# A change to a kernel

A Trainium2 kernel in raw Bass. Each change is traced through the code before it is run; then its result is given, and at the end why.

## The inputs

From the reference program:

~~~python
kernel_name = 'mk_perceiver_d2_seqx_r4_42bd12'
~~~

The reference program's inputs, by name, type and shape:

~~~text
x: float32 [1, 128, 256]
ctx_1024: float32 [1, 12544, 256]
mask_SxS_bc0: bool [128, 128]
L0_xattn_Wq: float32 [256, 256]
L0_xattn_Wk: float32 [256, 256]
L0_xattn_Wv: float32 [256, 256]
L0_xattn_hist_W: float32 [256, 512]
L0_xattn_hist_b: float32 [512]
L0_xattn_hist_ln_g: float32 [512]
L0_xattn_hist_ln_b: float32 [512]
L0_xattn_ctx_W1: float32 [512, 128]
L0_xattn_ctx_b1: float32 [128]
L0_xattn_ctx_W2: float32 [128, 1]
L0_xattn_ctx_b2: float32 [1]
L0_xattn_kg_W1: float32 [512, 256]
L0_xattn_kg_b1: float32 [256]
L0_xattn_kg_ln_g: float32 [256]
L0_xattn_kg_ln_b: float32 [256]
L0_xattn_kg_W2: float32 [256, 144]
L0_xattn_kg_b2: float32 [144]
L0_xattn_proj_W: float32 [256, 256]
L0_xattn_proj_b: float32 [256]
L0_attn_Wh: float32 [256, 256]
L0_attn_bh: float32 [256]
L0_attn_Wq: float32 [256, 256]
L0_attn_bq: float32 [256]
L0_attn_Wk: float32 [256, 256]
L0_attn_bk: float32 [256]
L0_attn_Wv: float32 [256, 256]
L0_attn_bv: float32 [256]
L0_attn_beta: float32 [256]
L0_attn_ln_w: float32 [256]
L0_attn_ln_b: float32 [256]
L0_attn_Wo: float32 [256, 256]
L0_attn_bo: float32 [256]
L0_ffn_Wg: float32 [16, 256]
L0_ffn_We_gate: float32 [16, 128, 256]
L0_ffn_We_up: float32 [16, 128, 256]
L0_ffn_We_down: float32 [16, 256, 128]
L0_ffn_Ws_gate: float32 [512, 256]
L0_ffn_Ws_up: float32 [512, 256]
L0_ffn_Ws_down: float32 [256, 512]
L0_ffn_Wsg: float32 [1, 256]
L1_xattn_Wq: float32 [256, 256]
L1_xattn_bq: float32 [256]
L1_xattn_Wo: float32 [256, 256]
L1_xattn_bo: float32 [256]
L1_attn_w_qkvff: float32 [1280, 256]
L1_attn_w_gated: float32 [256, 256]
L1_attn_b_gated: float32 [256]
L1_attn_w_proj: float32 [256, 256]
L1_attn_b_proj: float32 [256]
L1_attn_gn_w: float32 [256]
L1_attn_gn_b: float32 [256]
L1_attn_w_ff: float32 [256, 512]
L1_attn_rms_w: float32 [256]
L1_ffn_U1: float32 [256, 64]
L1_ffn_V1: float32 [64, 1024]
L1_ffn_b1: float32 [1024]
L1_ffn_U2: float32 [1024, 64]
L1_ffn_V2: float32 [64, 256]
L1_ffn_b2: float32 [256]
~~~

## The kernel

This version passes the check below. Parts that the changes do not touch are left out, as marked.

~~~python
from contextlib import ExitStack
import numpy as np
import concourse.bass as bass
from concourse import mybir
F32 = mybir.dt.float32
F32R = mybir.dt.float32r
U8 = mybir.dt.uint8
U32 = mybir.dt.uint32
ALU = mybir.AluOpType
ACT = mybir.ActivationFunctionType
AX_X = mybir.AxisListType.X
P = 128
T = 128
D = 256
KD = D // P
H = 16
HD = D // H
S = 12544
# ... lines 19 to 21 left out
CH = 256
NCH = S // CH
HB = CH // 2
PW = 2 * CH
NP = -(-NCH // 2)
GC = 8
GP = GC // 2
GW = GC * CH
# ... lines 30 to 35 stand in the diff
SUM_AT, MAX_COL, N_STAT = 2 * CT, 2 * CT + 1, 2 * CT + 2
QH = 4
QUARTERS = H // QH
BAND_ROWS = 2 * T
ROW_TOKENS = D // HD
NG = H // 2
VW = HD + 1
TILES = S // P
UT = 4
UK = UT * P
EU = -(-TILES // UT)
# ... lines 47 to 50 left out
LEAD = 3
NPB = 6
VT = 8
VG = -(-TILES // VT)
# ... lines 55 to 63 left out
        self.sem, self.names, self.at = sem, names.split(), 0
    def done(self, ins, name):
        assert self.names[self.at] == name, (self.names[self.at], name)
        self.at += 1
        ins.then_inc(self.sem, 1)
    def wait(self, eng, name):
        eng.wait_ge(self.sem, self.names.index(name) + 1)
def wait_at(eng, sem, value):
    if isinstance(value, int) and value <= 0:
        return
    eng.wait_ge(sem, value)
# ... lines 75 to 90 left out
def step_plan():
    steps, placed, turned = [], EU + LEAD, 1
# ... lines 93 to 102 left out
    at, out = 0, {}
    for name, width in parts:
# ... lines 105 to 113 left out
ACT_STEPS = """
g_w xT1 kT0 v0 kg_h kern_e
prob0_0 prob0_1 prob0_2 prob0_3 kq1
e_gate s_gate_e silu0 silu1 silu2 silu3 silu4 ffT gate1 hT"""
POOL_STEPS = """
half_power v_ones rstd1 rstd_kg rstd2 rstd_att rstd3 rstd4 rstd5 rms5 gn_rstd rstd6"""
DVE_STEPS = """
hist_constants hist_weights x_parts mask var1 xn1 g_shift cc_wide history_done q_blocks0 var_kg kg_n att0_0 att0_1
kg_hT att0_2 att0_3 kern_shift kernels s_max0 s_max1 probT0 s_max2 probT1 s_max3
probT2 probT3 o0 o0T x1 var2 xn2 xT2 v1
kv_blocks var_att gated1 gT x2 var3 xn3 xT3 g_neg hid0 hid1 mixed0 hid2 mixed1 hid3 mixed2 hid4 mixed3 x3 var4
xn4 xT4 q4_parts q_max q_stack o1 o1T x5 var5 xn5 xT5 ss5 xr xrT rot k_blocks5 scoreT0 scoreT1 scoreT2
scoreT3 gn_var y5n yT x5b var6 xn6 xT6 pT qT2 x6"""
CONST_COLS, N_CONST = pack_columns([
    ("ident", P), ("same_head", P), ("flip", P), ("sel_high", 4 * P), ("sel_low", 4 * P),
    ("iota", E)])
HIST_COLS, N_HIST = pack_columns([
# ... lines 131 to 142 left out
FFN_PIECES = 4
FFN_PIECE = N_FFN // FFN_PIECES
XW_COLS, N_XW = pack_columns([("x_w", KD * D), ("x_b", KD)])
# ... lines 146 to 154 left out
        at, width = CONST_COLS[name]
# ... lines 156 to 190 left out
def build_kernel(nc, k_scratch, v_scratch, ones_scratch, band_scratch, ctx_t, x_in, mask_in, mask_flip_in, const_in, hist_in, l0_in, rows0_in, xw_in, x_bo_in, x_o_in, l1_in, rows1_in, v_in,
                 tables_in, out):
    with ExitStack() as outer:
        def sem(name):
            return outer.enter_context(nc.semaphore(name))
        def sb(name, shape, dt=F32, scope=outer):
            return scope.enter_context(nc.sbuf_tensor(name, shape, dt))
        bank = outer.enter_context(nc.psum_tensor("bank", [P, 8, 512], F32))
# ... lines 199 to 203 left out
        ones = sb("ones", [P, 1])
        half_power = sb("half_power", [P, 2])
# ... lines 206 to 209 left out
        x_wts = sb("x_wts", [P, N_XW])
        zeros = sb("zeros", [P, H * BAND_ROWS * 3 // P])
        def part(tile, cols, name, k=None):
            at, width = cols[name]
            view = tile[:, at:at + width]
            return view if k is None else view.rearrange("p (k n) -> p k n", k=k)
        ident = part(const, CONST_COLS, "ident")
# ... lines 217 to 241 left out
        w2_wide = sb("w2_wide", [P, P], scope=la)
# ... lines 243 to 245 left out
        square = sb("square", [P, CT, CH], scope=la)
# ... lines 247 to 253 left out
        hidden = sb("hidden", [P, PW], scope=la)
        logits = sb("logits", [P, 2, GW], scope=la)
        pair_max = sb("pair_max", [P, 2, GP], scope=la)
        x_high = sb("x_high", [P, KD, D], F32R, scope=la)
# ... lines 258 to 264 stand in the diff
        hw_W = sb("hw_W", [P, KD * C2], scope=raw)
# ... lines 266 to 270 left out
        rows0 = sb("rows0", [1, N_ROWS0], scope=ab)
# ... lines 272 to 277 left out
        bands = sb("bands", [P, H, T, 3], scope=lb)
# ... lines 279 to 283 left out
        kern = sb("kern", [P, H, 9], scope=lb)
# ... lines 285 to 291 left out
        k_sig = sb("k_sig", [P, D], scope=lc)
# ... lines 293 to 298 left out
        att1 = sb("att1", [P, D], scope=lc)
        gT = sb("gT", [P, KD, T], scope=lc)
# ... lines 301 to 316 left out
        le = ExitStack()
# ... lines 318 to 323 left out
        neg_max = sb("neg_max", [P, 2, 32], F32R, scope=le)
        o_part = sb("o_part", [P, NG, T], scope=le)
# ... lines 326 to 338 stand in the diff
        v_w = sb("v_w", [64, N_V], scope=lh)
        rows1 = sb("rows1", [1, N_ROWS1], scope=lh)
# ... lines 341 to 346 stand in the diff
        sq = sb("sq", [P, D], scope=lf)
# ... lines 348 to 365 left out
        v_hist = {name: part(hw, HIST_COLS, name) for name in HIST_COLS}
# ... lines 367 to 374 left out
        dve_s = Steps(sem("dve_steps"), DVE_STEPS)
        act_s = Steps(sem("act_steps"), ACT_STEPS)
        pool_s = Steps(sem("pool_steps"), POOL_STEPS)
        h_loaded = [sem("h_loaded0"), sem("h_loaded1")]
        h_high, h_low, h_proj, h_sq = sem("h_high"), sem("h_low"), sem("h_proj"), sem("h_sq")
        h_add2, h_add1, h_ms, h_ve, h_rs = sem("h_add2"), sem("h_add1"), sem("h_ms"), sem("h_ve"), sem("h_rs")
        h_bc, h_rw, h_nm, h_eh = sem("h_bc"), sem("h_rw"), sem("h_nm"), sem("h_eh")
        h_w1, h_hid, h_w2, h_lg = sem("h_w1"), sem("h_hid"), sem("h_w2"), sem("h_lg")
        h_gm, h_p, h_ws = sem("h_gm"), sem("h_p"), sem("h_ws")
# ... lines 384 to 390 left out
        def pieces_of(group):
            lo, hi = GROUPS[group]
            at, width = lo % GC * CH, (hi - lo) * CH
            return [(part, c, at + part * GW // 2, min(GW // 2, width - part * GW // 2))
# ... lines 395 to 400 stand in the diff
        c_kp, c_kf, c_kh, c_kl = sem("c_kp"), sem("c_kf"), sem("c_kh"), sem("c_kl")
        c_vt, c_vc = sem("c_vt"), sem("c_vc")
        k_stored = [sem("k_stored0"), sem("k_stored1")]
        v_stored = [sem("v_stored0"), sem("v_stored1")]
        c_stack = [[sem(f"c_stack{b}{c}") for c in range(CHUNKS)] for b in range(2)]
        c_vals = [sem("c_vals0"), sem("c_vals1")]
        c_max, c_red, c_hm, c_nt = sem("c_max"), sem("c_red"), sem("c_hm"), sem("c_nt")
        c_sc, c_exp, c_wt = sem("c_sc"), sem("c_exp"), sem("c_wt")
# ... lines 409 to 414 stand in the diff
        exp_at, turn_at = {}, {}
# ... lines 416 to 423 left out
        def _(sp):
# ... lines 425 to 427 left out
            hist_src = ctx_t.rearrange("(k p) s -> p k s", p=P)
            def load_chunk(n):
                wait_at(sp, h_low, n - 1)
                sp.dma_start(hc_raw[:, n % 2], hist_src[:, :, n * CH:(n + 1) * CH]).then_inc(h_loaded[n % 2], 16)
            k_out = k_scratch.rearrange("w (m p) s -> w p m s", p=P)
            def store_keys(n):
                sp.wait_ge(c_kl, n + 1)
                cols = slice(n * CH, (n + 1) * CH)
# ... lines 436 to 453 stand in the diff
                    sp.dma_start(mask_bytes[:, 0], mask_in).then_inc(ld_mask, 16)
                    sp.dma_start(mask_bytes[:, 1], mask_flip_in).then_inc(ld_mask, 16)
                    sp.dma_start(rows_kg[:, :], rows0_in[:, 0:N_KG_ROWS]).then_inc(ld_kg, 16)
                    pool_s.wait(sp, "v_ones")
                    sp.dma_start(ones_scratch.rearrange("a (p k) -> (a p) k", k=TILES), ones_tile[:, :]).then_inc(c_ones, 16)
                    sp.dma_start(band_scratch.rearrange("h r j -> (h r j)").rearrange("(p k) -> p k", p=P),
                                 zeros[:, :]).then_inc(band_zeros, 16)
                if n % 6 == 5 and n // 6 - 1 in range(L0_PIECES):
# ... lines 462 to 486 stand in the diff
                    sp.wait_ge(c_sc, exp_at[EU * (s - 2) + ((c + 1) * CHUNK - 1) // UK][0] + 1)
                for at, which in ((0, 0), (HD, 1), (2 * HD + 1, 0)):
                    for hh in range(2):
                        row = 2 * HD * s + HD * hh
                        sp.dma_start(k_stack[s % 2][64 * hh + at:64 * hh + at + HD, cols].bitcast(F32),
                                     k_scratch[which, row:row + HD, cols]).then_inc(c_stack[s % 2][c], 16)
            def load_values(s):
                if s >= 2:
                    sp.wait_ge(c_wt, EU * (s - 1))
                sp.dma_start(vals[:, s % 2, :, 0:TILES * VW],
                             v_scratch[2 * s:2 * s + 2].rearrange("h p c -> p h c")).then_inc(c_vals[s % 2], 16)
# ... lines 498 to 500 left out
                    sp.dma_start(k_stack[b][row:row + 1, :].bitcast(F32), ones_scratch).then_inc(c_fill[b], 16)
# ... lines 502 to 510 stand in the diff
                load_keys(1, c)
# ... lines 512 to 517 left out
            sp.dma_start(x_o[:, :, :], x_o_in.rearrange("(k d) n -> d k n", d=HD)).then_inc(ld_xo, 16)
# ... lines 519 to 527 left out
        def _(pe):
            def product(out_ap, pairs):
                for n, (lhs, rhs) in enumerate(pairs):
                    last = nc.tensor.matmul(out_ap, lhs, rhs, start=(n == 0), stop=(n == len(pairs) - 1))
                return last
# ... lines 533 to 562 left out
            def weight_hidden(i, part_of):
                gb, at, width = i // GP % 2, i % GP * PW, pair_width(i)
# ... lines 565 to 567 left out
                if part_of == 0 and NP - 3 <= i < NP - 1:
                    pe.wait_ge(h_nm, CT * (NCH - 1))
                if part_of == 0 and i == NP - 1:
                    pe.wait_ge(h_hid, NP - 3)
# ... lines 572 to 576 left out
            def weight_logit(i):
# ... lines 578 to 584 stand in the diff
                wait_at(pe, c_vc, n)
                for m in range(KD):
                    cols = slice(m * P, (m + 1) * P)
                    last = product(bank[:, 7, m * CH:(m + 1) * CH],
                                   [(w[:, k, cols], v[:, b, k]) for k in range(KD)
                                    for w, v in ((x_high, hc_high), (x_low, hc_high), (x_high, hc_low))])
                last.then_inc(c_kp, 1)
            def values_turn(n):
                pe.wait_ge(c_kf, n + 1)
                for t in range(2):
                    for m in range(KD):
                        last = nc.tensor.transpose(bank[:, 7, t * D + m * P:t * D + (m + 1) * P],
                                                   k_full[:, n % 2, m, t * P:(t + 1) * P], ident)
                last.then_inc(c_vt, 1)
            dve_s.wait(pe, "x_parts")
            for n in range(NCH):
# ... lines 601 to 606 stand in the diff
                    spread_rstd(n - 1)
                if n % 2 == 1 and 0 <= (n - 7) // 2:
# ... lines 609 to 615 stand in the diff
            weight_hidden(NP - 3, 1)
            weight_logit(NP - 4)
# ... lines 618 to 628 stand in the diff
                    last = nc.tensor.transpose(bank[:, at, k * P:(k + 1) * P], src[:, k * P:(k + 1) * P], ident)
                pe_s.done(last, name_out)
            def bias(rows, cols, name, lo=0, width=None):
                at, n = cols[name]
                width = n if width is None else width
                return (ones_row[0:1, :], rows[0:1, at + lo:at + lo + width])
# ... lines 635 to 646 stand in the diff
            pe_s.done(product(bank[:, 0, 0:D], [(cc_wide[:, c], kg1[:, c]) for c in range(CT)]
                              + [bias(rows_kg, L0_ROWS, "kg_b1")]), "kg1")
# ... lines 649 to 658 left out
            for k in range(KD):
                last = nc.tensor.transpose(bank[:, 0, k * P:(k + 1) * P], kg_h[:, k * P:(k + 1) * P], ident)
            pe_s.done(last, "kg_t")
# ... lines 662 to 667 stand in the diff
                for hh in range(QH):
                    last = product(bank[:, 1 + b, hh * T:(hh + 1) * T],
# ... lines 670 to 700 left out
            dve_s.wait(pe, "o0T")
# ... lines 702 to 707 stand in the diff
            product(bank[:, 2, :], [(xT[:, k], kvh[:, k, 0:2 * D]) for k in range(KD)]
                    + [bias(rows0, L0_ROWS, "a_kvh", 0, 2 * D)])
            product(bank[:, 3, 0:D], [(xT[:, k], kvh[:, k, 2 * D:3 * D]) for k in range(KD)]
                    + [bias(rows0, L0_ROWS, "a_kvh", 2 * D, D)])
            for m in range(KD):
# ... lines 713 to 736 stand in the diff
            pe_s.done(product(bank[:, 1, 0:E + 1], [(xT[:, k], wg[:, k]) for k in range(KD)]), "gates")
            gate, up = part(wf, FFN_COLS, "gate", KD), part(wf, FFN_COLS, "up", KD)
# ... lines 739 to 750 left out
            def contract(r):
# ... lines 752 to 757 stand in the diff
                                                down[:, r * ER + n], start=True, stop=True)
# ... lines 759 to 762 left out
            pe.wait_ge(ld_ffn, 16 * FFN_PIECES)
# ... lines 764 to 923 left out
        def _(act):
            own = [0]
            def link(ins):
                own[0] += 1
                ins.then_inc(act_own, 1)
                act.wait_ge(act_own, own[0])
            A = nc.scalar.activation
            act.wait_ge(ld_hist, 32)
            act.wait_ge(ld_xw, 16)
            xb = part(x_wts, XW_COLS, "x_b")
            dve_s.wait(act, "hist_weights")
# ... lines 935 to 941 stand in the diff
                act.wait_ge(h_w1, i + 1)
                wait_at(act, h_w2, i)
                A(hidden[:, 0:width], bank[:, w1_bank(i), 0:width], ACT.Gelu, bias=v_hist["b1"]).then_inc(h_hid, 1)
            def features(i, c):
                group, at, width = i // GP, i % GP * PW, pair_width(i)
                if at % (GW // 2) == 0 and group >= 2:
                    act.wait_ge(h_ws, 2 * CT * (group - 2) + CT * (at // (GW // 2)) + c + 1)
                act.wait_ge(h_nm, CT * min(2 * i + 1, NCH - 1) + c + 1)
                A(eh[:, group % 2, c, at:at + width], normed[:, i % 2, c, 0:width], ACT.Gelu,
                  bias=v_hist["beta"][:, c:c + 1], scale=v_hist["g"][:, c:c + 1]).then_inc(h_eh, 1)
            def squares(n, half):
# ... lines 953 to 955 left out
                for c in (2 * half, 2 * half + 1):
                    ins = A(square[:, c, :], bank[:, 2 * (n % 2) + half, (c % 2) * CH:(c % 2 + 1) * CH], ACT.Square,
                            bias=b_centered[:, c:c + 1])
# ... lines 959 to 963 left out
            def weights(group):
                lo, hi = GROUPS[group]
                gb, cols = lo // GC % 2, slice(lo % GC * CH, (lo % GC + hi - lo) * CH)
# ... lines 967 to 970 left out
            def keys_full(n):
                act.wait_ge(c_kp, n + 1)
                wait_at(act, c_vt, n - 1)
                wait_at(act, c_kl, n - 1)
                for m in range(KD):
                    ins = A(k_full[:, n % 2, m, :], bank[:, 7, m * CH:(m + 1) * CH], ACT.Identity, bias=xb[:, m:m + 1])
                ins.then_inc(c_kf, 1)
            def values_copy(n):
                group, at = divmod(2 * n, VT)
                act.wait_ge(c_vt, n + 1)
                if at == 0:
                    wait_at(act, v_stored[group % 2], 16 * (group // 2))
                if n == 0:
                    pool_s.wait(act, "v_ones")
                A(vst[:, group % 2, :, at:at + 2, 0:HD].rearrange("p h t d -> p t h d"),
                  bank[:, 7, :].rearrange("p (t h d) -> p t h d", t=2, h=H), ACT.Copy).then_inc(c_vc, 1)
            high_part(0)
            high_part(1)
            def group_before(n):
                group = (n - GC - 7) // GC
# ... lines 991 to 995 left out
                    features(i, 2 * second + 1)
# ... lines 997 to 1009 stand in the diff
                    feature_pair(n - 1)
                if group_before(n) is not None:
# ... lines 1012 to 1017 stand in the diff
            feature_pair(NCH + 1)
# ... lines 1019 to 1035 stand in the diff
            act_s.done(A(v0[:, :], bank[:, 3, 0:D], ACT.Copy), "v0")
            dve_s.wait(act, "kg_n")
# ... lines 1038 to 1055 stand in the diff
            for r in range(E // ER + 1):
                pe_s.wait(act, f"expand{r}")
# ... lines 1058 to 1061 left out
            def maxima_row(s):
# ... lines 1063 to 1066 left out
                for hh in range(2):
                    row = 64 * hh + MAX_ROW
                    ins = A(q_stack[row:row + 1, s, :], bank[row:row + 1, at, 0:T], ACT.Copy)
                ins.then_inc(c_exp, 1)
            def exponentials(e):
                n, at = exp_at[e]
                width = T * len(unit_tiles(e % EU))
# ... lines 1074 to 1105 left out
        def _(pool):
# ... lines 1107 to 1116 left out
            pool_s.done(nc.gpsimd.memset(ones_tile[:, :], 1.0), "v_ones")
            def low_part(n, b):
                pool.wait_ge(h_high, n + 1)
                wait_at(pool, h_ws, n - 2 * GC)
                TT(hc_low[:, b], hc_raw[:, b], hc_high[:, b].bitcast(F32), ALU.subtract).then_inc(h_low, 1)
            def deviation(n):
                pool.wait_ge(h_ve, n + 1)
                wait_at(pool, h_bc, n)
                TT(h_rstd[:, :], h_var[:, :], half_power[:, 0:1].broadcast_to([P, 2]), ALU.pow).then_inc(h_rs, 1)
# ... lines 1126 to 1129 left out
            for m in range(NCH + 2):
                if 0 <= m - 2:
                    deviation(m - 2)
                if m < NCH:
# ... lines 1134 to 1143 stand in the diff
            power("gn_var", "gn_rstd", gn[:, 2, :], gn[:, 1, :])
            power("var6", "rstd6", rstd[:, :], var_eps[:, :])
        @block.vector
        def _(dve):
            V = nc.vector
            own = [0]
            def link(ins):
                own[0] += 1
                ins.then_inc(dve_own, 1)
                dve.wait_ge(dve_own, own[0])
            def done(ins, name):
                dve_s.done(ins, name)
                dve_s.wait(dve, name)
# ... lines 1157 to 1176 left out
            def keys_parts(n):
                b = n % 2
                dve.wait_ge(c_kf, n + 1)
                wait_at(dve, k_stored[b], 32 * (n // 2))
                V.tensor_copy(k_high[:, b], k_full[:, b]).then_inc(c_kh, 1)
                dve.wait_ge(c_kh, n + 1)
                V.tensor_tensor(k_low[:, b], k_full[:, b], k_high[:, b].bitcast(F32), ALU.subtract).then_inc(c_kl, 1)
# ... lines 1184 to 1188 left out
            def add_squares(n):
# ... lines 1190 to 1194 left out
                V.scalar_tensor_tensor(out=square1[:, :], in0=square2[:, 0, :], scalar=C2 * LN_EPS / P,
                                       in1=square2[:, 1, :], op0=ALU.add, op1=ALU.add).then_inc(h_add1, 1)
            def normalise(n, half):
                b, at = n % 2, n % 2 * CH
                dve.wait_ge(h_rw, n + 1)
                for c in (2 * half, 2 * half + 1):
                    wait_at(dve, h_eh, CT * (n // 2 - 2) + c + 1)
                    V.scalar_tensor_tensor(out=normed[:, n // 2 % 2, c, at:at + CH],
                                           in0=bank[:, 2 * b + half, (c % 2) * CH:(c % 2 + 1) * CH],
                                           scalar=b_centered[:, c:c + 1], in1=rstd_wide[:, :],
                                           op0=ALU.add, op1=ALU.mult).then_inc(h_nm, 1)
            def logit(i):
                group, at, width = group_of(i), i % GP * PW, pair_width(i)
                gb = i // GP % 2
                dve.wait_ge(h_w2, i + 1)
# ... lines 1210 to 1216 stand in the diff
                    V.tensor_reduce(group_stats[:, group, MAX_COL:MAX_COL + 1],
                                    pair_max[:, gb, pairs_of(group)[0] % GP:i % GP + 1], AX_X,
                                    ALU.max, negate=True).then_inc(h_gm, 1)
            def weighted_sum(group, half, c, lo, width):
                gb = GROUPS[group][0] // GC % 2
                dve.wait_ge(h_p, group + 1)
                part_of = eh[:, gb, c, lo:lo + width]
                V.tensor_tensor_reduce(part_of, part_of, logits[:, gb, lo:lo + width], 1.0, 0.0, ALU.mult, ALU.add,
                                       group_stats[:, group, half * CT + c:half * CT + c + 1]).then_inc(h_ws, 1)
# ... lines 1226 to 1234 left out
            def spread_x(name):
                dve.wait_ge(ld_small, 16)
                if name == "var1":
                    link(V.bn_stats(stats6[:, :], x[:, :]))
                    link(V.bn_aggr(mv[:, :], stats6[:, :]))
                    done(V.tensor_scalar(var_eps[:, :], mv[:, 1:2], LN_EPS, None, ALU.add), "var1")
                else:
# ... lines 1242 to 1249 stand in the diff
                group, piece = divmod(n - 2 * GC, GC)
                if 0 <= group:
# ... lines 1252 to 1271 left out
                weighted_sum(group, *p)
            logit(NP - 3)
# ... lines 1274 to 1280 stand in the diff
            for p in pieces_of(STEADY)[2:]:
                weighted_sum(STEADY, *p)
# ... lines 1283 to 1297 left out
            link(V.tensor_reduce(cc[:, :], g_cc[:, :, :].rearrange("p g (h c) -> p c (g h)", c=CT), AX_X, ALU.add))
# ... lines 1299 to 1306 stand in the diff
                src = x if src is None else src
# ... lines 1308 to 1310 left out
                pool_s.wait(dve, f"rstd{n}")
# ... lines 1312 to 1316 left out
            def turned(b):
                return bank[:, b, 0:D].rearrange("p (k t) -> p k t", k=KD)
            dve.wait_ge(ld_const, 16)
            def head_blocks(out, b, m, name=None):
                ins = V.tensor_tensor(out[:, m], b.unsqueeze(1).broadcast_to([P, 8, T]),
# ... lines 1322 to 1382 left out
            link(V.tensor_tensor(h_beta[:, :], bank[:, 3, 0:D], part(w0, L0_COLS, "beta"), ALU.add))
# ... lines 1384 to 1390 stand in the diff
            link(V.reciprocal(den[:, :], bank[:, 1, 0:D]))
# ... lines 1392 to 1394 left out
            link(V.tensor_tensor(att1[:, :], att1[:, :], part(w0, L0_COLS, "ln_w"), ALU.mult))
# ... lines 1396 to 1402 stand in the diff
            norm_turn(3)
# ... lines 1404 to 1489 left out
            done(V.tensor_copy(o1T[:, :].rearrange("p (b t) -> p b t", b=4), bank[0:HD, 0:4, :]), "o1T")
# ... lines 1491 to 1546 left out
def kernel(**inputs):
# ... lines 1548 to 1558 left out
    X, A, F = "L0_xattn_", "L0_attn_", "L0_ffn_"
# ... lines 1560 to 1569 left out
    rows0 = np.concatenate([a[X + "kg_b1"], a[X + "kg_b2"], a[X + "proj_b"]]
                           + [a[A + n][by_head] for n in ("bk", "bv", "bh")] + [a[A + "bo"]])[None]
# ... lines 1572 to 1594 left out
    k_scratch = nc.dram_tensor("k_scratch", (2, D, S), F32, kind="Internal").ap()
    v_scratch = nc.dram_tensor("v_scratch", (H, P, TILES * VW), F32, kind="Internal").ap()
    ones_scratch = nc.dram_tensor("ones_scratch", (1, S), F32, kind="Internal").ap()
    band_scratch = nc.dram_tensor("band_scratch", (H, BAND_ROWS, 3), F32, kind="Internal").ap()
# ... lines 1599 to 1601 left out
~~~

## The check

Each version is built for the chip and then run in the instruction-level simulator with its race detector on. The run must end, and the outputs must be finite and agree with the reference within bounds. A version can fail by a data race, a semaphore race, a deadlock, NaN or inf, wrong values, a read of memory that it has not written, or a refusal by the build. The simulator fills memory that was never written with NaN and refuses most reads of bytes that still belong to an earlier tile.

## Change 1, to the kernel above

~~~diff
--- before.py
+++ after.py
@@ -30,6 +30,10 @@
 GROUPS = [(8 * g, 8 * g + 8) for g in range(5)] + [(40, 44), (44, 48), (48, 49)]
 NGR = len(GROUPS)
 STEADY = 5
+LATER = 15
+EARLY = NCH - LATER
+VGE = -(-2 * EARLY // 8)
+LVT = 4
 FRONT_SLOT = 12
 C2 = 512
 CT = C2 // P
@@ -258,7 +262,7 @@
         x_low = sb("x_low", [P, KD, D], F32R, scope=la)
         ones_tile = sb("ones_tile", [P, TILES], scope=la)
         k_full = sb("k_full", [P, 2, KD, CH], scope=la)
-        cc_wide = k_full[:, NCH % 2].rearrange("p m (c t) -> p (m c) t", t=P)
+        cc_wide = square[:, 0:2].rearrange("p m (c t) -> p (m c) t", t=P)
         k_high = sb("k_high", [P, 2, KD, CH], F32R, scope=la)
         k_low = sb("k_low", [P, 2, KD, CH], F32R, scope=la)
         raw = ExitStack()
@@ -326,13 +330,17 @@
         acc = sb("acc", [P, NG, 2, VW], scope=le)
         o_den = sb("o_den", [P, H], scope=le)
         o1 = sb("o1", [P, D], scope=le)
-        o1T = sb("o1T", [HD, H * T], scope=le)
         prob = sb("prob", [P, NPB, 2, UT * T], scope=le)
         k_stack1 = sb("k_stack1", [P, S], F32R, scope=le)
         vals = sb("vals", [P, 2, 2, TILES * VW + 16], scope=le)
         lg = ExitStack()
         k_stack0 = sb("k_stack0", [P, S], F32R, scope=lg)
         k_stack = (k_stack0, k_stack1)
+        later_raw = sb("later_raw", [P, 2, KD, CH], scope=lg)
+        later_full = sb("later_full", [P, 2, KD, CH], scope=lg)
+        later_high = sb("later_high", [P, 2, KD, CH], F32R, scope=lg)
+        later_low = sb("later_low", [P, 2, KD, CH], F32R, scope=lg)
+        later_vst = sb("later_vst", [P, 2, H, LVT, VW], scope=lg)
         lg.close()
         lh = ExitStack()
         w1 = sb("w1", [P, N_L1], scope=lh)
@@ -341,6 +349,7 @@
         x_o = sb("x_o", [HD, ROW_TOKENS, D], scope=lh)
         tab = sb("tab", [P, N_TABLES], scope=lh)
         x_bo = sb("x_bo", [1, D], scope=lh)
+        o1T = sb("o1T", [HD, H * T], scope=lh)
         lh.close()
         le.close()
         lf = ExitStack()
@@ -395,6 +404,8 @@
                     for part in range(-(-width // (GW // 2))) for c in range(CT)]
         def pieces_before(n):
             return sum(len(pieces_of(g)) for g, (lo, hi) in enumerate(GROUPS) if hi <= n)
+        def logit_bank(i):
+            return 4 if i >= NP - 4 else 6
         def w1_bank(i):
             return {NP - 3: 2, NP - 2: 3}.get(i, 5)
         PIECES = sum(len(pieces_of(g)) for g in range(NGR))
@@ -409,6 +420,10 @@
         c_ev, c_ot, c_fill, ld_rows0 = sem("c_ev"), sem("c_ot"), [sem("c_fill0"), sem("c_fill1")], sem("ld_rows0")
         ld_kg = sem("ld_kg")
         c_ones = sem("c_ones")
+        l_loaded = [sem("l_loaded0"), sem("l_loaded1")]
+        l_kp, l_kf, l_vt, l_vc, l_kh, l_kl = sem("l_kp"), sem("l_kf"), sem("l_vt"), sem("l_vc"), sem("l_kh"), sem("l_kl")
+        l_k_stored = [sem("l_k_stored0"), sem("l_k_stored1")]
+        l_v_stored = [sem("l_v_stored0"), sem("l_v_stored1")]
         band_zeros, band_stored = sem("band_zeros"), sem("band_stored")
         band_loaded = [sem(f"band_loaded{b}") for b in range(QUARTERS)]
         exp_ring = Ring(EXP_BANKS)
@@ -436,18 +451,17 @@
                 sp.dma_start(k_out[0, :, :, cols], k_high[:, n % 2].bitcast(F32)).then_inc(k_stored[n % 2], 16)
                 sp.dma_start(k_out[1, :, :, cols], k_low[:, n % 2].bitcast(F32)).then_inc(k_stored[n % 2], 16)
             def store_values(g):
-                sp.wait_ge(c_vc, min(VT // 2 * (g + 1), NCH))
-                tiles = min(VT, TILES - g * VT)
+                sp.wait_ge(c_vc, min(VT // 2 * (g + 1), EARLY))
+                tiles = min(VT, 2 * EARLY - g * VT)
                 sp.dma_start(v_scratch[:, :, g * VT * VW:(g * VT + tiles) * VW].rearrange("h p (k c) -> p h k c", c=VW),
                              vst[:, g % 2, :, 0:tiles, :]).then_inc(v_stored[g % 2], 16)
-            for n in range(NCH + 8):
-                if n < NCH:
-                    load_chunk(n)
+            for n in range(NCH):
+                load_chunk(n)
                 if n == 1:
                     sp.dma_start(x_wts[:, :], xw_in).then_inc(ld_xw, 16)
-                if 0 <= n - 4 < NCH:
+                if 0 <= n - 4 < EARLY:
                     store_keys(n - 4)
-                if n % 4 == 0 and 0 <= n // 4 - 2 and n // 4 - 2 < VG - 1:
+                if n % 4 == 0 and 0 <= n // 4 - 2 and n // 4 - 2 < VGE:
                     store_values(n // 4 - 2)
                 if n == 7:
                     sp.dma_start(x[:, :], x_in).then_inc(ld_small, 16)
@@ -462,25 +476,44 @@
                     lo = (n // 6 - 1) * L0_PIECE
                     hi = min(lo + L0_PIECE, N_L0)
                     sp.dma_start(w0[:, lo:hi], l0_in[:, lo:hi]).then_inc(ld_l0, 16)
-            store_values(VG - 1)
-            dve_s.wait(sp, "history_done")
-            sp.dma_start(rows0[:, :], rows0_in).then_inc(ld_rows0, 16)
+            def load_later(i):
+                wait_at(sp, l_kp, i - 1)
+                n = EARLY + i
+                sp.dma_start(later_raw[:, i % 2], hist_src[:, :, n * CH:(n + 1) * CH]).then_inc(l_loaded[i % 2], 16)
+            def store_later(i):
+                cols = slice((EARLY + i) * CH, (EARLY + i + 1) * CH)
+                sp.wait_ge(l_kl, i + 1)
+                sp.dma_start(k_out[0, :, :, cols], later_high[:, i % 2].bitcast(F32)).then_inc(l_k_stored[i % 2], 16)
+                sp.dma_start(k_out[1, :, :, cols], later_low[:, i % 2].bitcast(F32)).then_inc(l_k_stored[i % 2], 16)
+            def store_later_values(g):
+                first = 2 * EARLY + g * LVT
+                tiles = min(LVT, TILES - first)
+                sp.wait_ge(l_vc, min(LVT // 2 * (g + 1), LATER))
+                sp.dma_start(v_scratch[:, :, first * VW:(first + tiles) * VW].rearrange("h p (k c) -> p h k c", c=VW),
+                             later_vst[:, g % 2, :, 0:tiles, :]).then_inc(l_v_stored[g % 2], 16)
             def load_ffn(n):
                 lo = n * FFN_PIECE
                 sp.dma_start(wf[:, lo:lo + FFN_PIECE],
                              l0_in[:, N_L0 + lo:N_L0 + lo + FFN_PIECE]).then_inc(ld_ffn, 16)
-            load_ffn(0)
-            sp.wait_ge(band_zeros, 16)
-            dve_s.wait(sp, "kernels")
-            sp.dma_start(band_scratch[:, T - 2:T + 1, :].rearrange("h r j -> h (r j)").unsqueeze(0),
-                         kern[0:1]).then_inc(band_stored, 16)
-            sp.wait_ge(band_stored, 16)
-            for b in range(QUARTERS):
-                sp.dma_start(bands[:, QH * b:QH * b + QH].rearrange("p h t j -> p h (t j)"),
-                             bass.AP(band_scratch.tensor, b * QH * BAND_ROWS * 3,
-                                     [[3, P], [BAND_ROWS * 3, QH], [1, T * 3]])).then_inc(band_loaded[b], 16)
-            for n in range(1, FFN_PIECES):
-                load_ffn(n)
+            for b in range(2):
+                sp.wait_ge(k_stored[b], 32 * ((EARLY + 1 - b) // 2))
+                sp.wait_ge(v_stored[b], 16 * ((VGE + 1 - b) // 2))
+            load_later(0)
+            load_later(1)
+            for i in range(LATER):
+                if i + 2 < LATER:
+                    load_later(i + 2)
+                store_later(i)
+                if i == 3:
+                    dve_s.wait(sp, "history_done")
+                    sp.dma_start(rows0[:, :], rows0_in).then_inc(ld_rows0, 16)
+                    load_ffn(0)
+                if i == 8:
+                    for n in range(1, FFN_PIECES):
+                        load_ffn(n)
+                if i >= 2 and i % 2 == 0:
+                    store_later_values(i // 2 - 1)
+            store_later_values((LATER - 1) // 2)
             def load_keys(s, c):
                 cols = slice(c * CHUNK, (c + 1) * CHUNK)
                 if s >= 2:
@@ -502,9 +535,13 @@
             dve_s.wait(sp, "x1")
             sp.wait_ge(c_ones, 16)
             fill(0)
+            for b in range(2):
+                sp.wait_ge(l_k_stored[b], 32 * ((LATER + 1 - b) // 2))
             for c in range(CHUNKS):
                 load_keys(0, c)
             dve_s.wait(sp, "x3")
+            for b in range(2):
+                sp.wait_ge(l_v_stored[b], 16 * (((LATER + 1) // 2 + 1 - b) // 2))
             load_values(0)
             fill(1)
             for c in range(CHUNKS):
@@ -578,7 +615,9 @@
                 width = pair_width(i)
                 pe.wait_ge(h_hid, i + 1)
                 wait_at(pe, h_lg, i)
-                nc.tensor.matmul(bank[:, 6, 0:width], w2_wide[:, :], hidden[:, 0:width],
+                if i == NP - 4:
+                    pe.wait_ge(h_rw, NCH)
+                nc.tensor.matmul(bank[:, logit_bank(i), 0:width], w2_wide[:, :], hidden[:, 0:width],
                                  start=True, stop=True).then_inc(h_w2, 1)
             def keys_product(n):
                 b = n % 2
@@ -601,6 +640,7 @@
                 project(n, 0)
                 if 1 <= n:
                     mean_square(n - 1)
+                if 1 <= n <= EARLY:
                     values_turn(n - 1)
                 project(n, 1)
                 if 1 <= n:
@@ -609,7 +649,32 @@
                     weight_logit((n - 7) // 2)
                 if 0 <= (n - 5) // 2:
                     weight_hidden((n - 5) // 2, (n - 5) % 2)
-                keys_product(n)
+                if n < EARLY:
+                    keys_product(n)
+            later_pe = [0]
+            def keys_later():
+                i = later_pe[0]
+                later_pe[0] += 1
+                if i == 0:
+                    pe.wait_ge(c_vc, EARLY)
+                if i < LATER:
+                    pe.wait_ge(l_loaded[i % 2], 16 * (i // 2 + 1))
+                    wait_at(pe, l_kf, i)
+                    xw_later = part(x_wts, XW_COLS, "x_w", KD)
+                    for m in range(KD):
+                        last = product(bank[:, 7, m * CH:(m + 1) * CH],
+                                       [(xw_later[:, k, m * P:(m + 1) * P], later_raw[:, i % 2, k]) for k in range(KD)])
+                    last.then_inc(l_kp, 1)
+                if i >= 1:
+                    pe.wait_ge(l_kf, i)
+                    if i == 1:
+                        pe.wait_ge(h_lg, NP - 4)
+                    wait_at(pe, l_vc, i - 1)
+                    for t in range(2):
+                        for m in range(KD):
+                            last = nc.tensor.transpose(bank[:, 6, t * D + m * P:t * D + (m + 1) * P],
+                                                       later_full[:, (i - 1) % 2, m, t * P:(t + 1) * P], ident)
+                    last.then_inc(l_vt, 1)
             mean_square(NCH - 1)
             weight_hidden(NP - 3, 0)
             spread_rstd(NCH - 1)
@@ -618,11 +683,12 @@
             weight_hidden(NP - 2, 0)
             weight_hidden(NP - 2, 1)
             weight_logit(NP - 3)
-            values_turn(NCH - 1)
             weight_hidden(NP - 1, 0)
             weight_hidden(NP - 1, 1)
             weight_logit(NP - 2)
             weight_logit(NP - 1)
+            keys_later()
+            keys_later()
             def turn(name_in, src, name_out, at=0, banks=None):
                 dve_s.wait(pe, name_in)
                 for k in range(KD):
@@ -635,12 +701,15 @@
             pe.wait_ge(ld_l0, 16 * L0_PIECES)
             pe.wait_ge(h_nm, CT * NCH)
             turn("xn1", xn, "xn1_t")
+            keys_later()
             act_s.wait(pe, "xT1")
             wq, wk, wv = (part(w0, L0_COLS, n, KD) for n in ("x_q", "x_k", "x_v"))
             for m in range(KD):
                 product(bank[:, 1, m * T:(m + 1) * T], [(wq[:, k, m * P:(m + 1) * P], xT[:, k]) for k in range(KD)])
                 product(bank[:, 2, m * T:(m + 1) * T], [(wk[:, k, m * P:(m + 1) * P], xT[:, k]) for k in range(KD)])
             pe_s.done(product(bank[:, 3, 0:D], [(xT[:, k], wv[:, k]) for k in range(KD)]), "qkv0")
+            keys_later()
+            keys_later()
             pe.wait_ge(ld_kg, 16)
             dve_s.wait(pe, "cc_wide")
             kg1, kg2 = part(w0, L0_COLS, "kg1", CT), part(w0, L0_COLS, "kg2", KD)
@@ -662,6 +731,8 @@
             dve_s.wait(pe, "kg_hT")
             pe_s.done(product(bank[:, 0, 0:H * 9], [(kg_hT[:, k], kg2[:, k]) for k in range(KD)]
                               + [bias(rows_kg, L0_ROWS, "kg_b2")]), "kg2")
+            for _ in range(4):
+                keys_later()
             def convolve(b):
                 pe.wait_ge(band_loaded[b], 16)
                 dve_s.wait(pe, f"att0_{b}")
@@ -702,6 +773,7 @@
             wo = part(w0, L0_COLS, "x_proj", KD)
             pe_s.done(product(bank[:, 1, 0:D], [(oT[:, k], wo[:, k]) for k in range(KD)]
                               + [bias(rows0, L0_ROWS, "proj_b")]), "proj0")
+            keys_later()
             turn("xn2", xn, "xn2_t")
             dve_s.wait(pe, "xT2")
             kvh, aq, ao = part(w0, L0_COLS, "a_kvh", KD), part(w0, L0_COLS, "a_q", KD), part(w0, L0_COLS, "a_o", KD)
@@ -713,24 +785,31 @@
                 last = product(bank[:, 4, m * T:(m + 1) * T],
                                [(aq[:, k, m * P:(m + 1) * P], xT[:, k]) for k in range(KD)])
             pe_s.done(last, "qkvh1")
+            keys_later()
             act_s.wait(pe, "kq1")
             dve_s.wait(pe, "v1")
             for m in range(KD):
                 nc.tensor.matmul(bank[:, 5, m * P:(m + 1) * P], k_sig[:, m * P:(m + 1) * P], v_lin[:, m * P:(m + 1) * P],
                                  start=True, stop=True)
             for m in range(KD):
-                last = nc.tensor.matmul(bank[:, 6, m:m + 1], k_sig[:, m * P:(m + 1) * P], ones[:, :],
+                last = nc.tensor.matmul(bank[:, 5, D + m:D + m + 1], k_sig[:, m * P:(m + 1) * P], ones[:, :],
                                         start=True, stop=True)
             pe_s.done(last, "kv1")
+            keys_later()
             dve_s.wait(pe, "kv_blocks")
             for m in range(KD):
                 nc.tensor.matmul(bank[:, 0, m * P:(m + 1) * P], q_sig[:, m], kv[:, m], start=True, stop=True)
                 last = nc.tensor.matmul(bank[:, 1, m * P:(m + 1) * P], q_sig[:, m], k_sum[:, m], start=True, stop=True)
             pe_s.done(last, "num_den")
-            turn("gated1", att1, "gated1_t", at=7)
+            keys_later()
+            keys_later()
+            turn("gated1", att1, "gated1_t")
             dve_s.wait(pe, "gT")
             pe_s.done(product(bank[:, 2, 0:D], [(gT[:, k], ao[:, k]) for k in range(KD)]
                               + [bias(rows0, L0_ROWS, "a_bo")]), "proj1")
+            keys_later()
+            keys_later()
+            assert later_pe[0] == LATER + 1
             turn("xn3", xn, "xn3_t")
             dve_s.wait(pe, "xT3")
             wg = part(w0, L0_COLS, "gates", KD)
@@ -752,6 +831,8 @@
                 dve_s.wait(pe, f"hid{r}")
                 if r >= 1:
                     dve_s.wait(pe, f"mixed{r - 1}")
+                else:
+                    pe.wait_ge(l_vc, LATER)
                 if r < E // ER:
                     for n in range(ER):
                         last = nc.tensor.matmul(bank[:, 6 + n // 2, (n % 2) * D:(n % 2 + 1) * D], hid[:, r % 2, n],
@@ -935,7 +1016,7 @@
             def high_part(n):
                 act.wait_ge(h_loaded[n % 2], 16 * (n // 2 + 1))
                 wait_at(act, h_proj, 2 * (n - 1))
-                wait_at(act, c_kp, n - 1)
+                wait_at(act, c_kp, min(n - 1, EARLY))
                 A(hc_high[:, n % 2], hc_raw[:, n % 2], ACT.Copy).then_inc(h_high, 1)
             def hide_act(i):
                 width = pair_width(i)
@@ -997,13 +1078,14 @@
             for n in range(NCH):
                 if n % 2 == 1 and 0 <= (n - 7) // 2:
                     hide_act((n - 7) // 2)
-                if 1 <= n:
+                if 1 <= n <= EARLY:
                     keys_full(n - 1)
                 squares(n, 0)
                 if 1 <= n and n + 1 < NCH:
                     high_part(n + 1)
+                if 1 <= n <= EARLY:
+                    values_copy(n - 1)
                 if 1 <= n:
-                    values_copy(n - 1)
                     widen(n - 1)
                 squares(n, 1)
                 if group_before(n - 1) is not None:
@@ -1012,6 +1094,26 @@
                     weights(group_before(n))
                 else:
                     feature_pair(n)
+            later_act = [0]
+            def copies_later():
+                i = later_act[0]
+                later_act[0] += 1
+                if i < LATER:
+                    act.wait_ge(l_kp, i + 1)
+                    wait_at(act, l_vt, i - 1)
+                    wait_at(act, l_kl, i - 1)
+                    for m in range(KD):
+                        ins = A(later_full[:, i % 2, m, :], bank[:, 7, m * CH:(m + 1) * CH], ACT.Identity, bias=xb[:, m:m + 1])
+                    ins.then_inc(l_kf, 1)
+                if i >= 1:
+                    group, at = divmod(2 * (i - 1), LVT)
+                    act.wait_ge(l_vt, i)
+                    if at == 0:
+                        wait_at(act, l_v_stored[group % 2], 16 * (group // 2))
+                    if i <= 4:
+                        dve_s.wait(act, "mask")
+                    A(later_vst[:, group % 2, :, at:at + 2, 0:HD].rearrange("p h t d -> p t h d"),
+                      bank[:, 6, :].rearrange("p (t h d) -> p t h d", t=2, h=H), ACT.Copy).then_inc(l_vc, 1)
             widen(NCH - 1)
             hide_act(NP - 4)
             feature_pair(NCH)
@@ -1019,17 +1121,19 @@
             hide_act(NP - 3)
             feature_pair(NCH + 2)
             feature_pair(NCH + 3)
-            keys_full(NCH - 1)
             hide_act(NP - 2)
-            values_copy(NCH - 1)
             weights(STEADY)
             hide_act(NP - 1)
             weights(STEADY + 1)
             weights(STEADY + 2)
+            copies_later()
             dve_s.wait(act, "g_shift")
             act_s.done(A(g_w[:, :], g_w[:, :], ACT.Exp), "g_w")
+            copies_later()
             pe_s.wait(act, "xn1_t")
             act_s.done(A(xT[:, :, :], bank[:, 0, 0:D].rearrange("p (k t) -> p k t", k=KD), ACT.Copy), "xT1")
+            for _ in range(3):
+                copies_later()
             pe_s.wait(act, "qkv0")
             dve_s.wait(act, "history_done")
             act_s.done(A(kT[:, :, :], bank[:, 2, 0:D].rearrange("p (m t) -> p m t", m=KD), ACT.Copy), "kT0")
@@ -1038,18 +1142,34 @@
             act_s.done(A(kg_h[:, :], kg_n[:, :], ACT.Gelu), "kg_h")
             dve_s.wait(act, "kern_shift")
             act_s.done(A(kern[:, :, :], kern[:, :, :], ACT.Exp), "kern_e")
+            act.wait_ge(band_zeros, 16)
+            dve_s.wait(act, "kernels")
+            act.dma_start(band_scratch[:, T - 2:T + 1, :].rearrange("h r j -> h (r j)").unsqueeze(0),
+                          kern[0:1]).then_inc(band_stored, 16)
+            copies_later()
+            act.wait_ge(band_stored, 16)
+            for b in range(QUARTERS):
+                act.dma_start(bands[:, QH * b:QH * b + QH].rearrange("p h t j -> p h (t j)"),
+                              bass.AP(band_scratch.tensor, b * QH * BAND_ROWS * 3,
+                                      [[3, P], [BAND_ROWS * 3, QH], [1, T * 3]])).then_inc(band_loaded[b], 16)
+            for _ in range(3):
+                copies_later()
             for h in range(H):
                 if h % QH == 0:
                     dve_s.wait(act, f"s_max{h // QH}")
                 ins = A(conv[:, h, :], conv[:, h, :], ACT.Exp, bias=s_max[:, h:h + 1], accum_out=s_sum[:, h:h + 1])
                 if h % QH == QH - 1:
                     act_s.done(ins, f"prob0_{h // QH}")
+            copies_later()
             pe_s.wait(act, "qkvh1")
             dve_s.wait(act, "xT2")
             link(A(k_sig[:, :], bank[:, 2, 0:D], ACT.Sigmoid))
             abq = part(w0, L0_COLS, "a_bq")
             link(A(q_sig[:, 0, :], bank[:, 4, 0:T], ACT.Sigmoid, bias=abq[:, 0:1]))
             act_s.done(A(q_sig[:, 1, :], bank[:, 4, T:2 * T], ACT.Sigmoid, bias=abq[:, 1:2]), "kq1")
+            for _ in range(6):
+                copies_later()
+            assert later_act[0] == LATER + 1
             dve_s.wait(act, "g_neg")
             act_s.done(A(e_gate[:, :], e_log[:, 0:E], ACT.Exp, bias=g_neg[:, :]), "e_gate")
             act_s.done(A(s_gate[:, :], e_log[:, E:E + 1], ACT.Exp, scale=-1.0), "s_gate_e")
@@ -1134,10 +1254,27 @@
                     low_part(m, m % 2)
                 if m == FRONT_SLOT + 1:
                     power("var1", "rstd1", rstd[:, :], var_eps[:, :])
+            def parts_later(i):
+                b = i % 2
+                pool.wait_ge(l_kf, i + 1)
+                wait_at(pool, l_k_stored[b], 32 * (i // 2))
+                nc.gpsimd.tensor_copy(later_high[:, b], later_full[:, b]).then_inc(l_kh, 1)
+                pool.wait_ge(l_kh, i + 1)
+                TT(later_low[:, b], later_full[:, b], later_high[:, b].bitcast(F32), ALU.subtract).then_inc(l_kl, 1)
+            for i in range(0, 4):
+                parts_later(i)
             power("var_kg", "rstd_kg", rstd[:, :], var_eps[:, :])
+            for i in range(4, 9):
+                parts_later(i)
             power("var2", "rstd2", rstd[:, :], var_eps[:, :])
+            for i in range(9, 11):
+                parts_later(i)
             power("var_att", "rstd_att", rstd[:, :], var_eps[:, :])
+            for i in range(11, 13):
+                parts_later(i)
             power("var3", "rstd3", rstd[:, :], var_eps[:, :])
+            for i in range(13, LATER):
+                parts_later(i)
             power("var4", "rstd4", rstd[:, :], var_eps[:, :])
             power("var5", "rstd5", rstd[:, :], var_eps[:, :])
             power("ss5", "rms5", r_one[:, 1:2], r_one[:, 0:1], 1)
@@ -1210,7 +1347,7 @@
                 if i % GP == 0 and i >= 2 * GP:
                     dve.wait_ge(h_ws, pieces_before((i // GP - 1) * GC))
                     dve.wait_ge(h_gm, i // GP - 1)
-                V.tensor_scalar(logits[:, gb, at:at + width], bank[:, 6, 0:width], v_hist["b2"], None, ALU.add,
+                V.tensor_scalar(logits[:, gb, at:at + width], bank[:, logit_bank(i), 0:width], v_hist["b2"], None, ALU.add,
                                 ALU.max, accum_out=pair_max[:, gb, i % GP:i % GP + 1]).then_inc(h_lg, 1)
                 if i == pairs_of(group)[-1]:
                     dve.wait_ge(h_lg, i + 1)
@@ -1242,8 +1379,9 @@
                     pool_s.wait(dve, "rstd1")
                     done(V.tensor_scalar(xn[:, :], x[:, :], mv[:, 0:1], rstd[:, :], ALU.subtract, ALU.mult), "xn1")
             for n in range(NCH):
-                if 0 <= n - 1:
+                if 1 <= n <= EARLY:
                     keys_parts(n - 1)
+                if 1 <= n:
                     variance(n - 1)
                 if n % 2 == 0 and 0 <= (n - 8) // 2:
                     logit((n - 8) // 2)
@@ -1274,7 +1412,6 @@
             for group, p in left[5:]:
                 weighted_sum(group, *p)
             logit(NP - 2)
-            keys_parts(NCH - 1)
             for p in pieces_of(STEADY)[0:2]:
                 weighted_sum(STEADY, *p)
             logit(NP - 1)
@@ -1299,8 +1436,8 @@
             link(V.tensor_scalar(cc[:, :], cc[:, :], g_one[:, :], None, ALU.mult))
             done(V.tensor_copy(cc_wide[:, :, :], cc[:, :].unsqueeze(2).broadcast_to([P, CT, P])), "cc_wide")
             for b in range(2):
-                dve.wait_ge(k_stored[b], 32 * ((NCH + 1 - b) // 2))
-                dve.wait_ge(v_stored[b], 16 * ((VG + 1 - b) // 2))
+                dve.wait_ge(k_stored[b], 32 * ((EARLY + 1 - b) // 2))
+                dve.wait_ge(v_stored[b], 16 * ((VGE + 1 - b) // 2))
             dve.wait_ge(pe_s.sem, 1)
             done(V.memset(gone[:, :], 0.0), "history_done")
             def layer_norm(n, src=None):
@@ -1384,7 +1521,7 @@
             done(V.tensor_copy(v_lin[:, :], bank[:, 2, D:2 * D]), "v1")
             pe_s.wait(dve, "kv1")
             link(V.tensor_tensor(kv[:, :, :], turned(5), same_head.unsqueeze(1).broadcast_to([P, KD, P]), ALU.mult))
-            link(V.tensor_copy(gT[:, 0, 0:KD], bank[:, 6, 0:KD]))
+            link(V.tensor_copy(gT[:, 0, 0:KD], bank[:, 5, D:D + KD]))
             done(V.tensor_tensor(k_sum[:, :, :], same_head.unsqueeze(1).broadcast_to([P, KD, P]),
                                  gT[:, 0, 0:KD].unsqueeze(2).broadcast_to([P, KD, P]), ALU.mult), "kv_blocks")
             pe_s.wait(dve, "num_den")
@@ -1396,7 +1533,7 @@
             link(V.tensor_tensor(att1[:, :], att1[:, :], part(w0, L0_COLS, "ln_b"), ALU.add))
             done(V.tensor_tensor(att1[:, :], att1[:, :], h_beta[:, :], ALU.mult), "gated1")
             pe_s.wait(dve, "gated1_t")
-            done(V.tensor_copy(gT[:, :, :], turned(7)), "gT")
+            done(V.tensor_copy(gT[:, :, :], turned(0)), "gT")
             pe_s.wait(dve, "proj1")
             done(V.scalar_tensor_tensor(out=x[:, :], in0=bank[:, 2, 0:D], scalar=0.0, in1=x[:, :], op0=ALU.max,
                                         op1=ALU.add), "x2")
~~~

### Trace

1. Hunks in order.
 - Constants: LATER=15, EARLY=34, VGE=ceil(68/8)=9, LVT=4.
 - `cc_wide` moves from `k_full` to `square[:, 0:2]`.
 - `o1T` moves from scope `le` to `lh`. Five `later_*` buffers join `lg` after `k_stack0`.
 - `logit_bank` gives bank 4 for the last four pairs. `l_*` semaphores are added.
 - SP: the front loop stops keys and values at chunk 34. `load_later`, `store_later` and `store_later_values` are added. Band DMAs leave SP. Waits are added before `load_keys` and `load_values`.
 - PE: `keys_later` uses banks 7 and 6. kv1 sums move to bank 5, gated1 to bank 0. Expand waits on `l_vc`.
 - ACT: `copies_later` and the band DMAs are added.
 - Pool: `parts_later` is added between the powers.
 - DVE: the `EARLY` bounds, `logit_bank`, and the new bank reads.

2. Front SP loop. Keys are stored for n-4 < 34, so n reaches 37. Values go at n=8,12,...,40 (groups 0..8). Group 8 waits `min(36, 34)`=34 and stores 68-64=4 tiles. Final waits: `k_stored` 32*17 on both parities; `v_stored` 16*5 and 16*4. These match 34 chunks and 9 groups.

3. Does ACT's `high_part` hang now that `c_kp` stops? `min(n - 1, EARLY)` caps the wait at 34, and `keys_product` runs for n<34. The last `values_turn` is 33 at n=34, with `keys_full(33)` and `values_copy(33)` also at n=34. The counts reach 34.

4. Bank 4 for logits. NP=25. In the PE loop the last `weight_logit` is (47-7)//2=20, still in bank 6. Pair 21 follows `spread_rstd(NCH - 1)` and waits `pe.wait_ge(h_rw, NCH)`; pairs 22 to 24 each wait `h_lg` >= i. `keys_later` enters bank 6 only after `pe.wait_ge(h_lg, NP - 4)`=21, which covers logits 0..20.

5. Bank 7: call 0 waits `c_vc` 34, so the last early value copy has left the bank. Later products wait `l_kf` >= i, after ACT has read chunk i-1. Bank 6 transposes wait `l_vc` >= i-1. Expand takes banks 6 and 7 after `pe.wait_ge(l_vc, LATER)`, the last ACT read of either.

6. Can the split streams deadlock? PE call i needs ACT call i-1; ACT call i needs PE call i and Pool part i-2.
 - PE places calls 0,1 | xn1_t | 2 | qkv0 | 3,4 | kg2 | 5..8 | proj0 | 9 | qkvh1 | 10 | kv1 | 11 | num_den | 12,13 | proj1 | 14,15: 16 in all.
 - ACT places 0 | g_w | 1 | xT1 | 2,3,4 | kern_e and band store | 5 | bands | 6,7,8 | prob | 9 | kq1 | 10..15: also 16.
 - ACT call 3 needs PE call 3, past qkv0, which needs xT1, already issued.
 - ACT call 6 needs part 4, after rstd_kg, which precedes kern_e.
 - ACT call 13 needs part 11, after rstd_att; var_att needs num_den, which PE issues before call 12.
 - ACT call 14 needs part 12, placed before rstd3.
 No cycle appears.

7. SP against these streams. `load_later(i)` waits `l_kp` >= i-1, so loads run two ahead. `store_later(3)` needs part 3, before rstd_kg. History_done is then awaited; it needs only early stores and one PE step. At i=14, `store_later_values(6)` waits `l_vc` 14; the last call waits min(16, 15)=15. Groups 0..7 cover 30 tiles, the last holding 2. Final waits are 32*8 and 32*7 for keys and 64 on each parity for values, which are the numbers issued.

8. Buffer reuse. `later_full` slot i%2 is rewritten after `l_vt` >= i-1 and `l_kl` >= i-1, both its readers. `later_high` waits `l_k_stored` 32*(i//2), both DMAs of chunk i-2; `later_low` follows on Pool behind that same wait. `later_raw` is refilled after the product of i-2. `later_vst` waits `l_v_stored`. Two outstanding DMAs on one key semaphore are awaited only at full totals.

9. Operands. Pool touches only SBUF in `parts_later`. The kv1 sums in bank 5 columns 256 and 257 are single matmuls with start; the Trainium skill says a starting matmul clears written-bits and not data, so the other columns survive. gated1 into bank 0 waits on DVE's `gated1`, after the numerator read.

10. Every byte of `later_vst`: who writes it? Shape [P, 2, 16, 4, 17]. The ACT copy writes `later_vst[:, group % 2, :, at:at + 2, 0:HD]`, columns 0..15 of 17. The store sends `later_vst[:, g % 2, :, 0:tiles, :]`, all 17, into `v_scratch`. For group 0, values 0 and 1 fill tiles 0..3 in columns 0..15; column 16 has no writer.

11. Could column 16 be set elsewhere? It is the ones column that makes each row's denominator (VW = HD + 1). For `vst`, ACT waits Pool's `v_ones`; its fill falls in left-out lines. The name `later_vst` is new, so unchanged left-out lines cannot name it, and the diff names it only at allocation, store and copy. Its i <= 4 wait on DVE `mask` orders it after that step, but no added line makes DVE write this buffer.

12. Could the address carry the ones over from `vst`? The placement is in left-out lines. `later_vst` lies after `k_stack0` and four later buffers; nothing ties its base to `vst` modulo 17 words. Even if it overlies old bytes, they belong to another tensor.

13. Consequence: `load_values` brings the 30 late tiles' column 16 into `vals`, whose extra column sums to the denominator. At best these are stale numbers, at worst NaN. The first event is the read by `store_later_values(0)`.

14. Remaining places. `cc_wide` in `square` is written after the squares are consumed and read by kg1; what overlays `square` is left out. The SBUF total cannot be formed.

15. Weighing: counts, banks and call order close. The unwritten ones column is met on every schedule at the first late value store. The forecast is a read of memory this buffer never wrote, with NaN or wrong values as the less likely label should that read go unremarked.

Verdict before the run: it reads memory that it has not written, or goes out of bounds (chance of passing: 10 in 100).

### Result

The version read memory that it had not written, or went out of bounds.

~~~text
RuntimeError: Attempt to read data for sbuf tensor later_vst (id: 122) accessed memory that's potentially conflicting with
  - vst (line 201, 
~~~

## Trying a fix

Step 10 found this fault: `store_later_values` reads all 17 columns of `later_vst`, the copy writes 16, so column 16 still belongs to `vst`, the tensor the message names before it is cut. The fill must follow the last `vst` store and precede the late copies.

~~~diff
--- before.py
+++ after.py
@@ -1112,5 +1112,5 @@
                         wait_at(act, l_v_stored[group % 2], 16 * (group // 2))
                     if i <= 4:
-                        dve_s.wait(act, "mask")
+                        dve_s.wait(act, "history_done")
                     A(later_vst[:, group % 2, :, at:at + 2, 0:HD].rearrange("p h t d -> p t h d"),
                       bank[:, 6, :].rearrange("p (t h d) -> p t h d", t=2, h=H), ACT.Copy).then_inc(l_vc, 1)
@@ -1440,4 +1440,5 @@
                 dve.wait_ge(v_stored[b], 16 * ((VGE + 1 - b) // 2))
             dve.wait_ge(pe_s.sem, 1)
+            link(V.memset(later_vst[:, :, :, :, HD], 1.0))
             done(V.memset(gone[:, :], 0.0), "history_done")
             def layer_norm(n, src=None):
~~~

DVE fills column 16 of both slots after its `k_stored` and `v_stored` waits; ACT's copies follow `history_done`, and each value store follows `l_vc`. `history_done` needs `g_w`, placed ahead of the new wait's needs: PE call 1 takes only ACT call 0, so no cycle appears. The remaining risk is a left-out tensor under `later_vst`, such as `ones_tile` with its DMA still open, or a second fault that the first hid. Chance of passing: 77 in 100.

The patched version passed the check.

The run confirms the patch in the simulator only; it was not run on a chip. It cures the fault: column 16 now gets 1.0. It adds an order: ACT's call 1, ahead of `xT1`, now waits for `history_done`. The fill need only precede the late value stores, not the late copies as said before the run, since the copies write columns 0 to 15 alone; the wait on ACT serves the stores through `l_vc`. The forecast's "only ACT call 0" is false: PE call 1 also has `pe.wait_ge(h_lg, NP - 4)` and an `l_loaded` wait. That `history_done` needs `g_w` guesses at left-out lines. No run tested either hunk alone.

## Why change 1 failed

The deciding rule comes from the check's text: most reads of bytes that still belong to an earlier tile are refused, this store's among them, so every column that a store sends must first be written in the new buffer. Before the change, the front path had `vst` and ACT's wait on `v_ones`; the fill of its column is not printed. A chip would be harmed (not run): column 16 would reach `v_scratch` as whatever lay there and enter `vals`.

The trace in hindsight. The forecast was right, and step 10 decided it; steps 11 and 13 carried it to the first store. Steps 1 and 5 misname one place: the wait `pe.wait_ge(l_vc, LATER)` and the matmuls into banks 6 and 7 stand in `contract`, not in expand. Step 7's "only" is false too: `history_done` also follows the DVE steps placed before it, `cc_wide` among them. Recounted: `VGE` 9, early totals 32*17 and 16*5 and 16*4, `keys_later` 16 calls, `copies_later` 16 calls, late groups 8 covering 30 tiles, late totals 32*8 and 32*7. Step 12 left the placement open because it is not printed; the message settles that `later_vst` overlies bytes of `vst`, and the checker counts them as foreign. Step 13's "stale numbers" is likely what such bytes would hold on a chip. Steps 11, 12 and 14 rested partly on left-out lines. The patched version bears out the counts and bank order of steps 2 to 8 in the simulator only, with ACT's first value copies now waiting on `history_done` in place of `mask`.

To carry over. When a change gives a staging buffer a second copy under a new name, list every column the store reads and find a write to each in the new buffer, by its name or through a view of it; a constant column filled once for the old buffer does not come along.
